# A change to a kernel

A Trainium2 kernel in raw Bass. Each change is traced through the code before it is run; then its result is given, and at the end why.

## The inputs

From the reference program:

~~~python
kernel_name = 'mk_gnn_resnorm_d2_gnn_r8_2a0757'
~~~

The reference program's inputs, by name, type and shape:

~~~text
x: float32 [12500, 128]
src: int32 [200000]
dst: int32 [200000]
edge_attr_128: float32 [200000, 128]
L0_gnn_W_l: float32 [128, 128]
L0_gnn_W_r: float32 [128, 128]
L0_gnn_att: float32 [4, 32]
L0_gnn_bias: float32 [128]
L0_gnn_ln_gamma: float32 [128]
L0_gnn_ln_beta: float32 [128]
L1_gnn_W1: float32 [128, 128]
L1_gnn_b1: float32 [128]
L1_gnn_W2: float32 [128, 128]
L1_gnn_b2: float32 [128]
~~~

## The kernel

This version passes the check below. Parts that the changes do not touch are left out, as marked.

~~~python
from contextlib import ExitStack
import concourse.bass as bass
from concourse import mybir
F32 = mybir.dt.float32
I32 = mybir.dt.int32
ALU = mybir.AluOpType
ACT = mybir.ActivationFunctionType
AX = mybir.AxisListType
P = 128
D = 128
H = 4
C = D // H
T = 8
G = P * T
U = 4
UP = 10
R = 5
HC = C + 1
WC = H * HC + H
NA = 48
DW = D + H
PITCH = 144
# ... lines 23 to 26 left out
LAST = 2
REAL = 12500
SPAN = 2 * P
# ... lines 30 to 36 stand in the diff
    def __add__(self, n):
        return Group(self.j, self.c + n, self.u)
    def times(self, a, b=0):
        return a * self.c + b if self.j is None else self.j * (self.u * a) + (a * self.c + b)
    def use(self, a, b, ring=U):
        at = a * (self.c // ring) + b
        return at if self.j is None else self.j * (a * (self.u // ring)) + at
    def at_least(self, n):
        return self.j is not None or self.c >= n
def node_loop(eng, pairs, stages):
    def steps(j, numbers):
        for c in numbers:
            for stage, lag in stages:
                if j is not None or 0 <= c - lag < pairs:
                    stage(Group(j, c - lag, UP))
    steps(None, range(UP))
    with eng.Fori(0, pairs // UP - 1) as j:
# ... lines 54 to 71 stand in the diff
    def part(j, steps, last):
        held, used = [], 0
        for table, width, lag, limit in wants:
            lo, hi = max(steps[0] - lag, 0), min(last - lag, limit)
            n = max(hi - lo, 0) * width
            while len(pool) < used + n:
                pool.append(eng.alloc_register(f"{tag}_{len(pool)}"))
            regs, used = pool[used:used + n], used + n
            if n:
                eng.load(regs, table[0:1, bass.ds(lo * width if j is None else j * (U * width) + lo * width, n)])
            held.append((lo, width, regs))
        def near(k, g):
            lo, width, regs = held[k]
            return regs[(g.c - lo) * width:(g.c - lo + 1) * width]
        for c in steps:
            step(Group(j, c), near)
# ... lines 88 to 96 left out
def wait_alone(eng, waits, sem, value):
    eng.wait_ge(sem, value)
    eng.sem_inc(waits, 1)
class Chain:
    def __init__(self, eng, sem):
        self.eng, self.sem, self.base, self.n = eng, sem, 0, 0
    def at(self, base, n=0):
        self.base, self.n = base, n
    def mark(self, ins):
        self.n += 1
        ins.then_inc(self.sem, 1)
    def link(self, ins):
        self.mark(ins)
        self.eng.wait_ge(self.sem, self.base + self.n)
# ... lines 111 to 117 stand in the diff
    tiles_of_last = -(-last_edges // P)
    def tiles(g):
        return tiles_of_last if g.j is None and g.c == groups - 1 else T
    ctx = ExitStack()
    with ctx:
        def sb(name, shape, dt=F32):
            return ctx.enter_context(nc.sbuf_tensor(name, shape, dt))
        def pb(name, shape):
            return ctx.enter_context(nc.psum_tensor(name, shape, F32))
        xl_table = nc.dram_tensor("xl_table", (nodes, DW), F32, kind="Internal").ap()
# ... lines 128 to 131 left out
        rows = [sb(f"rows{s}", [P, T, PITCH]) for s in range(U)]
        ident = sb("ident", [P, P])
        iota_i = sb("iota_i", [P, P], I32)
        node_row = sb("node_row", [P, P])
        ids_i = sb("ids_i", [P, blocks], I32)
        node_id = sb("node_id", [P, blocks])
        w_lr = sb("w_lr", [P, 2 * D + H])
# ... lines 139 to 154 left out
        starts = sb("starts", [1, groups + EXTRA + 2], I32)
        spots = groups // U + LAST
        homes = sb("homes", [1, spots + 2], I32)
# ... lines 158 to 164 stand in the diff
        xr_more = sb("xr_more", [P, D])
        node_of = [sb(f"node_of{s}", [P, G]) for s in range(2)]
        edge_of = [sb(f"edge_of{s}", [P, T, P]) for s in range(2)]
        relu_h = [sb(f"relu_h{s}", [P, T, D]) for s in range(2)]
        prod = sb("prod", [P, T, D])
        wmsg = [sb(f"wmsg{s}", [P, T, WC]) for s in range(2)]
# ... lines 171 to 182 left out
        ph = [pb(f"ph{s}", [P, T, D]) for s in range(2)]
        pT1, pT2 = pb("pT1", [P, 512]), pb("pT2", [P, 512])
        pA = [pb(f"pA{s}", [P, 512]) for s in range(2)]
# ... lines 186 to 193 left out
        back = pT1[:, 3 * P:3 * P + 2 * H]
        weights = by_head(pT1[:, 2 * P:2 * P + H * T])
        near_row = pT2[:, T * NA:T * NA + P]
        pick = pA[1][0:1, 256:256 + WC]
        pens_across = pA[0][0:H, 256:256 + 2 * P]
        lr_bank = [t[:, :, :].rearrange("p t d -> p (t d)").rearrange("p (b k) -> p b k", b=2) for t in ph]
        firsts_bank = pA[0][:, 0:groups]
        pool_waits, pe_waits, v_waits, sp_waits, act_waits = (
            nc.alloc_semaphore(n) for n in ("pool_waits", "pe_waits", "v_waits", "sp_waits", "act_waits"))
        sems = {}
        def S(name):
            if name not in sems:
                sems[name] = nc.alloc_semaphore(name)
            return sems[name]
# ... lines 208 to 218 left out
        sums_blocks = sums_table[0:nodes, :].rearrange("(j q p b) k -> j p q b k", q=UP, b=2, p=P)
        def slots(t, width=D):
            flat = t[:, 0:G].bitcast(F32) if t in dst_row else \
# ... lines 222 to 227 stand in the diff
        ring_w = (slots(edge_of[0], DW) + slots(edge_of[1], DW))[0:R]
        ring_c = (slots(node_of[0]) + slots(node_of[1]))[0:R]
# ... lines 230 to 233 left out
        xr_pair, e_self_pair, sums_pair = split(xr[:, 0:blocks, :]), split(e_self), split(sums)
# ... lines 235 to 239 left out
        with nc.Block() as block:
            @block.sync
# ... lines 242 to 247 stand in the diff
                    s = q.c % (2 * R)
# ... lines 249 to 257 stand in the diff
                        sp.wait_ge(S("xr_ready"), q.times(1, 1))
                        sp.dma_start(xr_rows[:, bass.ds(q.times(1, 1 - R), R), :], xr_of[:, bass.ds(q.times(1, 1 - R), R), :])\
# ... lines 260 to 262 left out
            def _(pool):
                pool.memset(ident[:, :], 0.0).then_inc(S("ident0"), 1)
                pool.wait_ge(S("ident0"), 1)
                pool.affine_select(out=ident[:, :], in_=ident[:, :], compare_op=ALU.not_equal, fill=1.0,
                                   base=0, pattern=[[-1, P]], channel_multiplier=1).then_inc(S("ident_ready"), 1)
                pool.iota(iota_i[:, :], pattern=[[1, P]], base=0, channel_multiplier=0).then_inc(S("iota_ready"), 1)
# ... lines 269 to 286 left out
                link(pool.memset(att_heads[:, :], 0.0))
# ... lines 288 to 298 stand in the diff
                def across(q):
                    pe.wait_ge(S(f"x_in{q.c % (2 * R)}"), q.use(16, 16, 2 * R))
                    if q.at_least(2):
                        pe.wait_ge(S("xT_ready"), q.times(1, -1))
                    for b in range(2):
                        ins = pe.transpose((pT1, pT2)[q.c % 2][:, b * P:(b + 1) * P], ring_x[q.c % (2 * R)][:, b, :],
                                           ident[:, :])
                    ins.then_inc(S("x_taken"), 1)
                def product(q):
                    pe.wait_ge(S("xT_ready"), q.times(1, 1))
# ... lines 309 to 314 left out
                    for b in range(2):
                        ins = pe.matmul(lr_bank[q.c % 2][:, b, 0:DW + D], ring_a[q.c % R][:, b, :], w_lr[:, :],
# ... lines 317 to 323 left out
            def _(act):
# ... lines 325 to 329 left out
                ends = a["dst"][1:1 + groups * G].rearrange("(o g e) -> o g e", o=1, e=G)
# ... lines 331 to 336 left out
                for first in range(real, nodes, P):
                    n = min(P, nodes - first)
                    act.dma_start(x1_table[first:first + n, :], win[0:n, 0:D]).then_inc(S("pad_out"), 16)
                def copy_xT(q):
                    act.wait_ge(S("x_taken"), q.times(1, 1))
                    pT = (pT1, pT2)[q.c % 2]
                    act.activation(ring_a[q.c % R], pT[:, 0:2 * P].rearrange("p (b n) -> p b n", b=2), ACT.Copy)\
                       .then_inc(S("xT_ready"), 1)
                def copy_out(q):
                    s = q.c % R
# ... lines 347 to 353 stand in the diff
                node_loop(act, pairs, [(copy_xT, 0), (copy_out, 1)])
# ... lines 355 to 357 left out
            def _(v):
                done = 0
                def link(ins):
                    nonlocal done
                    done += 1
                    ins.then_inc(S("node_chain"), 1)
                    v.wait_ge(S("node_chain"), done)
# ... lines 365 to 385 left out
                def hidden_self(q):
# ... lines 387 to 390 left out
                    v.tensor_tensor(h_self, ring_w[q.c % R][:, :, 0:D], r, ALU.add).then_inc(S("self_added"), 1)
# ... lines 392 to 399 left out
                span_counts = spans[:, :].rearrange("o (g k) -> o g k", k=2)[:, :, 1]
# ... lines 401 to 407 stand in the diff
            if "xl" in tables:
                for s in range(R):
                    eng.wait_ge(S(f"xl_out{s}"), 16 * (pairs // R))
        SET = 1864
        room = sums[:, :, :].rearrange("p b k -> p (b k)")
        msets = room[:, 3 * groups * T:3 * groups * T + (1 + LAST) * SET].rearrange("p (f w) -> p f w", w=SET)
        at_x, at_xl, at_sums, at_pair, at_tmp, at_stat = 0, 256, 520, 792, 808, 816
        at_agg, at_self, at_norm, at_out = 840, 1096, 1352, 1608
        def piece(k, at, width=2 * D):
# ... lines 417 to 426 left out
        def at_rows(table, eng, start, width):
            at = eng.snap(start, min_val=0, max_val=nodes - SPAN)
            return bass.AP(table.tensor, at * width, [[2 * width, P], [1, 2 * width]])
        def load_rows(eng, start, k, landed):
            for at, table, width in ((at_x, a["x"], D), (at_xl, xl_table, DW), (at_pair + 2 * H, e_table, H)):
                eng.dma_start(piece(k, at, 2 * width), at_rows(table, eng, start, width)).then_inc(S(landed), 16)
        def stats_at(k0, k1):
            return msets[:, k0:k1, at_stat:at_stat + 24].rearrange("p f (b s) -> p f b s", b=2)
# ... lines 435 to 441 stand in the diff
        def left_over(eng, tag, body, left, size, span=None):
            n, n16 = eng.alloc_register(f"{tag}_n"), eng.alloc_register(f"{tag}_n16")
# ... lines 444 to 452 left out
        def add_up(pe, bank, parts):
            for k, part in enumerate(parts):
                ins = pe.matmul(bank, ident[:, :], part, start=(k == 0), stop=(k == len(parts) - 1))
# ... lines 456 to 466 left out
        def scaled(act, k, of, bank):
            st = piece(k, at_stat, 24).rearrange("p (b s) -> p b s", b=2)
            for b in range(2):
                ins = act.activation(in_two(of)[:, b, :], in_two(bank)[:, b, :], ACT.Identity,
# ... lines 471 to 478 left out
        def weights_in(v, k0, k1, link):
            su, pair = sums_of(k0, k1), pair_of_weights(k0, k1)
            n = k1 - k0
# ... lines 482 to 488 stand in the diff
        def weights_out(v, k0, k1, link):
            su, pair = sums_of(k0, k1), pair_of_weights(k0, k1)
            n = k1 - k0
            den = su[:, :, :, 0:H * HC].rearrange("p f b (h k) -> p f b h k", k=HC)[:, :, :, :, C]
            by_node = lambda t: t.rearrange("p f (b h) -> p f b h", b=2)
# ... lines 494 to 523 left out
        def refine(v, k0, k1, tag, n):
# ... lines 525 to 531 left out
            v.scalar_tensor_tensor(guess, square, 1.5, guess, ALU.add, ALU.mult).then_inc(S(f"{tag}_root"), 1)
# ... lines 533 to 536 left out
        def load_group(sp, g):
            s, n = g.c % U, tiles(g)
            sp.wait_ge(S("dst_taken0"), g.times(1, 1))
            sp.dma_start(dst_near[s][:, 0:n + 2], bass.AP(a["dst"].tensor, g.times(G), [[n, P], [1, n + 2]]))\
              .then_inc(S(f"near_in0{s}"), 16)
# ... lines 542 to 549 stand in the diff
            @block.sync
# ... lines 551 to 556 stand in the diff
                def step(g, near):
                    if g.j is None and g.c >= groups:
                        return
                    if merge_phase(g) == 3:
                        m = merge_of(g)
                        sp.load([home], homes[0:1, bass.ds(m.times(1), 1)])
                        wait_alone(sp, sp_waits, S("e_out"), 16)
                        wait_alone(sp, sp_waits, S("m_residual"), m.times(1, 1))
                        load_rows(sp, home, 0, "m_rows_in")
                    s = g.c % U
                    span = near(g)
                    if g.at_least(1):
                        sp.dma_start(xr_win[s][:, :], window(span[0])).then_inc(S(f"xr_in{s}"), 16)
                    else:
                        load_group(sp, g)
                        load_group(sp, g + 1)
                        sp.wait_ge(S("xr_out"), 16 * len(range(0, pairs, UP)))
                        sp.dma_start(xr_win[s][:, :], xr_table[0:P, :]).then_inc(S(f"xr_in{s}"), 16)
                        for q in range(R, pairs, UP):
                            sp.dma_start(xr_rows[:, q:q + R, :], xr_of[:, q:q + R, :]).then_inc(S("xr_out"), 16)
                        tables_stored(sp, ("xr", "xl"))
                    sp.reg_mov(base, span[0])
                    def further():
                        sp.reg_add(base, base, P)
                        sp.reg_add(n_more, n_more, 1)
                        wait_alone(sp, sp_waits, S("xr_more_used"), sp.snap(n_more, min_val=1, max_val=1 << 20))
                        sp.dma_start(xr_more[:, :], window(base)).then_inc(S("xr_more_in"), 16)
                    further_windows(sp, n, span, further)
                    if not g.at_least(1):
# ... lines 586 to 619 stand in the diff
                                                 ("pe_n", "pe_n_hide", "pe_n_in", "pe_n_sum", "pe_n_win"))
                for r in (n_hide, n_in, n_sum, n_win):
                    pe.reg_mov(r, 0)
                count = lambda r: pe.snap(r, min_val=1, max_val=1 << 20)
                pe.sem_inc(S("xr_more_used"), 1)
                pe.sem_inc(S("node_more_used"), 1)
# ... lines 626 to 637 stand in the diff
                    def product(xr_of, one_hot, stop):
                        by_tile = one_hot.rearrange("n (t p) -> n t p", t=T)
                        return [pe.matmul(h[:, k:min(k + 4, tiles(g)), :], xr_of[:, :], by_tile[:, k:min(k + 4, tiles(g)), :],
                                          start=False, stop=stop) for k in range(0, tiles(g), 4)]
                    def further():
                        pe.reg_add(n_hide, n_hide, 1)
                        pe.reg_add(n_in, n_in, 16)
                        wait_alone(pe, pe_waits, S("node_more_made"), count(n_hide))
                        pe.wait_ge(S("xr_more_in"), count(n_in))
                        product(xr_more, node_more, False)[-1].then_inc(S("xr_more_used"), 1)
                        wait_alone(pe, pe_waits, S("xr_more_used"), count(n_hide) + 1)
# ... lines 649 to 667 left out
                def sum_up(g, span):
# ... lines 669 to 684 left out
                    ins = visit(0)
                    if not (g.j is None and g.c + 2 >= groups):
                        ins = turn_pens(g + 2)
                    ins.then_inc(S("summed"), 1)
                def pick_last(g):
                    wait_alone(pe, pe_waits, S("win_ready"), count(n_win))
# ... lines 691 to 694 left out
                    pe.wait_ge(S("m_agg"), m.times(1, 1))
                    combine(pe, k).then_inc(S("m_added"), 1)
# ... lines 697 to 704 stand in the diff
                        pe.matmul(ph[0][:, 0, :], ident[:, :], ident[:, :], start=True, stop=True)
                def step(g, near):
                    more = not (g.j is None and g.c >= groups)
                    beyond = not (g.j is None and g.c + 1 >= groups)
                    if not g.at_least(1):
# ... lines 710 to 715 stand in the diff
                    if more:
                        pe.wait_ge(S("run_ready"), g.times(1, 1))
                        run_h = by_head(run, tiles(g))
                        pe.transpose(pT1[0:H, 0:P], run_h[:, :, tiles(g) - 1], ident[:, :])
                        pe.transpose(pT1[0:H, P:2 * P], run_h[:, :, 0], ident[:, :]).then_inc(S("ends_across"), 1)
# ... lines 721 to 724 left out
                    if more:
                        wait_alone(pe, pe_waits, S("carry_ready"), g.times(1, 1))
# ... lines 727 to 892 left out
            def _(v):
# ... lines 894 to 897 left out
                count = lambda r: v.snap(r, min_val=1, max_val=1 << 20)
# ... lines 899 to 908 stand in the diff
                    v.memset(limits, -float(real))
# ... lines 910 to 918 left out
                    v.sem_inc(S("homes_made"), 1)
# ... lines 920 to 938 left out
                def further_one_hots(g, span):
                    s = g.c % U
                    first, to = first_node[:, s:s + 1], tiles(g) * P
                    ids = dst_row[s][:, 1:1 + to].rearrange("n (p t) -> n p t", t=tiles(g))
                    def further():
# ... lines 944 to 946 left out
                        v.tensor_scalar(first, first, float(P), None, ALU.add).then_inc(S("more_chain"), 1)
                        v.wait_ge(S("more_chain"), count(n_hide))
                        v.tensor_scalar(in_tiles(node_more, tiles(g)), ids, first, None, ALU.is_equal).then_inc(S("node_more_made"), 1)
# ... lines 950 to 955 left out
                def prepare(g):
# ... lines 957 to 964 stand in the diff
                     .then_inc(S("pens_made"), 1)
                def maxima(g):
# ... lines 967 to 973 stand in the diff
                                                   ALU.add, ALU.max))
# ... lines 975 to 984 stand in the diff
                    if g.at_least(1):
# ... lines 986 to 1000 left out
                def edge_one_hot(g, span):
# ... lines 1002 to 1005 left out
                    one_hot = lambda k: v.tensor_tensor(edge_of[k][:, 0:n_of, :], dst_rel[:, 0:n_of].unsqueeze(2).to_broadcast([P, n_of, P]),
# ... lines 1007 to 1017 left out
                def shift(g):
# ... lines 1019 to 1032 left out
                     .then_inc(S("shifted_ready"), 1)
                    wait_alone(v, v_waits, S("shifted_ready"), g.times(1, 1))
# ... lines 1035 to 1046 stand in the diff
                        weighted(v, k).then_inc(S("m_agg"), 1)
                def merge_stats(m, k, tag):
# ... lines 1049 to 1053 left out
                def merge_root(m, k0, k1, tag):
                    refine(v, k0, k1, tag, m.times(1, 1)).then_inc(S(f"{tag}_offset"), 1)
# ... lines 1056 to 1059 left out
                def clear_neighbours(m):
                    n = (blocks + 1) * P - m.c * clear if m.j is None else clear
                    v.tensor_copy(neigh_t[:, bass.ds(m.times(clear), min(n, clear))], zero[:, :].to_broadcast([P, min(n, clear)]))
                def step(g, near):
# ... lines 1064 to 1074 stand in the diff
                    if not (g.j is None and g.c + 1 >= groups):
                        further_one_hots(g + 1, near(g + 1))
                    if g.at_least(1):
                        carry(last)
                    if more:
                        across(g)
                    if not (g.j is None and g.c + 2 >= groups):
                        first_of(g + 2)
                    if g.at_least(1):
                        edge_one_hot(last, near(last))
                    if not (g.j is None and g.c + 1 >= groups):
                        prepare(g + 1)
                    if more:
                        shift(g)
                    phase, m = merge_phase(g), merge_of(g)
                    if phase == 1:
                        merge_in(m, 0, 1)
                    if phase == 2:
                        merge_stats(m, 0, "m_a")
                    if phase == 3:
                        merge_gamma(m, 0)
                        clear_neighbours(m)
                    if phase == 4:
                        merge_stats(m, 0, "m_b")
                    if more:
                        weigh(g)
                    if phase == 1:
                        merge_weigh(m, 0, 1)
                    if phase == 2:
                        merge_root(m, 0, 1, "m_a")
                    if phase == 4:
                        merge_root(m, 0, 1, "m_b")
# ... lines 1107 to 1202 left out
                    def link(ins):
                        links[0] += 1
                        ins.then_inc(S(f"rest_link{links[0]}"), 1)
                        wait_alone(v, v_waits, S(f"rest_link{links[0]}"), n())
# ... lines 1207 to 1240 left out
        last = groups - 1
# ... lines 1242 to 1249 left out
        def out_rows(eng, start):
            at = eng.snap(start, min_val=0, max_val=nodes - P)
            return bass.AP(out.tensor, at * D, [[D, P], [1, D]])
        with nc.Block() as block:
            @block.sync
            def _(sp):
# ... lines 1256 to 1260 left out
                def rows_of(start):
                    at = sp.snap(start, min_val=0, max_val=nodes - P)
                    return bass.AP(x1_table.tensor, at * D, [[D, P], [1, D]])
                def load(g):
# ... lines 1265 to 1271 stand in the diff
                        sp.dma_start(attr[s][p:p + parts, 0:w, :].rearrange("p t d -> p (t d)"), src).then_inc(S(f"attr_in{s}"), 16)
# ... lines 1273 to 1275 left out
                def step(g, near):
                    if in_range(g, groups):
                        load(g)
                    if in_range(g + -2, windows):
                        load_window(g + -2, near(0, g + -2)[0])
# ... lines 1281 to 1293 left out
            def _(pool):
# ... lines 1295 to 1301 stand in the diff
                        wait_alone(pool, pool_waits, S(f"src_in1{s}"), j * 16 + 16)
                        gather(s, T)
                for s in range(U):
                    wait_alone(pool, pool_waits, S(f"src_in1{s}"), 16 * (groups // U))
                    gather(s, tiles(Group(None, groups - U + s)))
            @block.tensor
            def _(pe):
                n, n_sum = pe.alloc_register("pe1_n"), pe.alloc_register("pe1_n_sum")
                pe.reg_mov(n_sum, 0)
                pe.sem_inc(S("neigh_summed"), U)
                def visit(bank, s, one_hot, n, parts=(0, 1)):
                    for k in parts:
                        m = rows[s][:, :, 0:D] if k else attr[s]
                        for t in range(n):
                            ins = pe.matmul(bank, m[:, t, :], one_hot[:, t, :], start=(k == 0 and t == 0),
# ... lines 1317 to 1368 left out
                def step(g, near):
                    if g.j is None and g.c == last - 1:
                        sum_attr(g)
                        across(g)
                        up(g + -1)
                        down(g + -2)
                        sum_rows(g, near(0, g))
                        down(g + -1)
                    elif g.j is None and g.c == last:
                        across(g)
                        sum_attr(g)
                        up(g + -1)
                        sum_rows(g, near(0, g))
                    else:
                        for stage, lag in ((across, 0), (up, 1), (down, 2)):
                            if in_range(g + -lag, windows):
                                stage(g + -lag)
                        if in_range(g, groups):
                            sum_group(g, near(0, g))
# ... lines 1388 to 1426 left out
                def step(g, near):
                    root_first = tail_place(g + -1) == 0
                    if root_first:
                        take_root(g + -1)
                    if in_range(g, windows):
                        add_b1(g)
                    if in_range(g + -1, windows):
                        if not root_first:
                            take_root(g + -1)
                        finish(g + -1, near(0, g + -1)[0])
# ... lines 1437 to 1520 left out
                def step(g, near):
                    past = g.c - last if g.j is None else -1
                    if in_range(g, groups):
                        mark(g)
                    if past == 2:
                        return
                    if in_range(g + -2, windows):
                        leaky(g + -2)
                    if past <= 0 and in_range(g + -3, windows):
                        stats(g + -3)
                        invert(g + -3)
                    if in_range(g + -LAG, groups):
                        add(g + -LAG, near(1, g + -LAG))
                    if in_range(g + -1, windows):
                        h_in(g + -1, near(2, g + -1)[0])
                    if past == 0:
                        stats(g + -2)
                    if in_range(g, groups):
                        mark_further(g, near(0, g))
                    if past == 0:
                        invert(g + -2)
                    if past == 1:
                        leaky(g + -1)
                        for k in (g + -2, g + -1):
                            stats(k)
                            invert(k)
# ... lines 1547 to 1569 left out
    src, dst = np.asarray(inputs["src"]), np.asarray(inputs["dst"])
    n, edges = x.shape[0], src.shape[0]
    blocks = -(-(n + 1) // (2 * UP * P)) * 2 * UP
    groups = -(-edges // (U * G)) * U
# ... lines 1574 to 1593 left out
~~~

## The check

Each version is built for the chip and then run in the instruction-level simulator with its race detector on. The run must end, and the outputs must be finite and agree with the reference within bounds. A version can fail by a data race, a semaphore race, a deadlock, NaN or inf, wrong values, a read of memory that it has not written, or a refusal by the build. The simulator fills memory that was never written with NaN and refuses most reads of bytes that still belong to an earlier tile.

## Change 1, to the kernel above

~~~diff
--- before.py
+++ after.py
@@ -30,7 +30,7 @@
 LAG = 1
 BACK = 3
 TAIL = 3
-AHEAD = 3
+RING = 2 * U
 class Group:
     def __init__(self, j, c, u=U):
         self.j, self.c, self.u = j, c, u
@@ -54,18 +54,22 @@
         steps(j, range(UP, 2 * UP))
     steps(None, range(pairs, pairs + max(lag for _, lag in stages)))
 def sweep(eng, groups, step, ends=None, layer=0, back=1):
-    def part(tag, j, first, steps, lo, n):
+    pool = []
+    def part(j, first, steps, lo, n):
         regs = []
         if ends is not None:
-            regs = [eng.alloc_register(f"ends{layer}_{tag}_{k}") for k in range(2 * n)]
-            eng.load(regs, ends[0:1, bass.ds(2 * first if j is None else j * (2 * U), 2 * n)])
+            while len(pool) < 2 * n:
+                pool.append(eng.alloc_register(f"ends{layer}_{len(pool)}"))
+            regs = pool[0:2 * n]
+            eng.load(regs, ends[0:1, bass.ds(2 * first if j is None else j * (2 * RING), 2 * n)])
         for c in steps:
-            step(Group(j, c), lambda g: (regs[2 * (g.c - lo)], regs[2 * (g.c - lo) + 1]))
-    part("head", None, 0, range(back), 0, max(2, back))
-    with eng.Fori(0, groups // U - 1) as j:
-        part("body", j, 0, range(back, U + back), 0, U + max(2, back))
-    base = groups - U
-    part("tail", None, base, range(base + back, groups + back), base, U)
+            step(Group(j, c, RING), lambda g: (regs[2 * (g.c - lo)], regs[2 * (g.c - lo) + 1]))
+    loops = (groups - back - (RING - 1)) // RING
+    done = RING * loops
+    part(None, 0, range(back), 0, max(2, back))
+    with eng.Fori(0, loops) as j:
+        part(j, 0, range(back, RING + back), 0, RING + max(2, back))
+    part(None, done, range(done + back, groups + back), done, groups - done)
 def walk(eng, tag, groups, step, back, extra=0, wants=(), unrolled=0):
     loops = (groups - back) // U - unrolled
     pool = []
@@ -111,7 +115,7 @@
 def build(nc, a, out, edges, groups, blocks):
     nodes, real = blocks * P, REAL
     pairs = blocks // 2
-    assert groups % U == 0 and groups > U and pairs % UP == 0 and pairs > UP
+    assert groups % U == 0 and groups > 2 * RING and (groups - U) % RING == 0 and pairs % UP == 0 and pairs > UP
     assert nodes - 2 * UP * P <= real <= nodes - SPAN
     assert edges % T == 0 and 0 < groups * G - edges < G
     last_edges = edges - (groups - 1) * G
@@ -158,7 +162,7 @@
         xr = sb("xr", [P, blocks + 1, D])
         sums = sb("sums", [P, blocks, WC])
         e_self = sb("e_self", [P, blocks, H])
-        src_idx = [sb(f"src_idx{s}", [P, T], I32) for s in range(U)]
+        src_idx = [sb(f"src_idx{s}", [P, T], I32) for s in range(RING)]
         dst_near = [sb(f"dst_near{s}", [P, T + 2], I32) for s in range(U)]
         dst_row = [sb(f"dst_row{s}", [P, G + T], I32) for s in range(U)]
         xr_win = [sb(f"xr_win{s}", [P, D]) for s in range(U)]
@@ -222,6 +226,13 @@
                 t[:, :, :].rearrange("p t d -> p (t d)") if len(t.shape) == 3 else t[:, :]
             return [flat[:, k:k + 2 * width].rearrange("p (b d) -> p b d", b=2)
                     for k in range(0, G - 2 * width + 1, 2 * width)]
+        assert U * PITCH <= 3 * groups
+        pre_rows = sums[:, :, :].rearrange("p b k -> p (b k)")[:, 0:U * T * PITCH].rearrange("p (s t k) -> p s t k", s=U, t=T)
+        rows_of_slot = [t[:, :, :] for t in rows] + [pre_rows[:, s] for s in range(U)]
+        pre_pairs = [(g, t) for g in range(U) for t in range(0, T, 2)]
+        pre_x = [relu_h[1][:, t:t + 2, :] for t in range(0, T, 2)]
+        def row_slot(g):
+            return (g.c + U) % RING
         row_slots = slots(rows[0]) + slots(rows[1]) + slots(rows[2]) + slots(rows[3])
         ring_x, ring_a = row_slots[0:2 * R], row_slots[2 * R:3 * R]
         ring_b = (slots(edge_of[0]) + slots(edge_of[1]))[0:R]
@@ -242,6 +253,11 @@
             def _(sp):
                 for t, n in ((w_lr[:, 0:D], "W_l"), (w_lr[:, DW:DW + D], "W_r")):
                     sp.dma_start(t, a[n]).then_inc(S("products_in"), 16)
+                def load_numbers(k):
+                    sp.dma_start(src_idx[k][:, :], bass.AP(a["src"].tensor, k * G, [[T, P], [1, T]]))\
+                      .then_inc(S(f"src_in0{k}"), 16)
+                for k in range(U):
+                    load_numbers(k)
                 def load(q):
                     if q.at_least(2 * R):
                         sp.wait_ge(S("x_taken"), q.times(1, 1 - 2 * R))
@@ -249,9 +265,9 @@
                     sp.dma_start(ring_x[s], x_pair[q.times(1)]).then_inc(S(f"x_in{s}"), 16)
                 def store(q):
                     s = q.c % R
-                    if q.j is None and q.c < AHEAD:
-                        sp.dma_start(src_idx[q.c][:, :], bass.AP(a["src"].tensor, q.c * G, [[T, P], [1, T]]))\
-                          .then_inc(S(f"src_in0{q.c}"), 16)
+                    if q.j is None and q.c < U // 2:
+                        load_numbers(U + 2 * q.c)
+                        load_numbers(U + 2 * q.c + 1)
                     sp.wait_ge(S("xl_ready"), q.times(1, 1))
                     sp.dma_start(xl_pair[q.times(1)], ring_w[s]).then_inc(S(f"xl_out{s}"), 16)
                     if s == R - 1 and q.c % UP < R:
@@ -288,11 +304,12 @@
                 for h in range(H):
                     link(pool.tensor_copy(att_heads[C * h:C * (h + 1), h:h + 1], att_col[C * h:C * (h + 1), :]))
                 pool.sem_inc(S("consts_made"), 1)
-                def add_linear(q):
-                    pool.wait_ge(S("self_summed"), q.times(1, 1))
-                    e_of = e_self_pair[:, q.times(1)]
-                    pool.tensor_tensor(e_of, e_of, ring_w[q.c % R][:, :, D:DW], ALU.add).then_inc(S("e_made"), 1)
-                node_loop(pool, pairs, [(add_linear, 0)])
+                for k in range(U):
+                    pool.wait_ge(S(f"src_in0{k}"), 16)
+                    for t in range(T):
+                        pool.indirect_dma_start(pre_rows[:, k, t, 0:D], None, a["x"][:, :],
+                                                bass.IndirectOffsetOnAxis(ap=src_idx[k][:, t:t + 1], axis=0))\
+                            .then_inc(S(f"gathered0{U + k}"), 16)
             @block.tensor
             def _(pe):
                 pe.wait_ge(S("ident_ready"), 1)
@@ -347,7 +364,7 @@
                     act.wait_ge(S("lr_ready"), q.times(1, 1))
                     if q.at_least(R):
                         act.wait_ge(S(f"xl_out{s}"), q.use(16, 0, R))
-                        act.wait_ge(S("e_made"), q.times(1, 1 - R))
+                        act.wait_ge(S("self_added"), q.times(1, 1 - R))
                     act.activation(ring_w[s], lr_bank[q.c % 2][:, :, 0:DW], ACT.Copy).then_inc(S("xl_ready"), 1)
                     act.activation(xr_pair[:, q.times(1)], lr_bank[q.c % 2][:, :, DW:DW + D], ACT.Copy)\
                        .then_inc(S("xr_ready"), 1)
@@ -401,7 +418,6 @@
                 v.tensor_scalar(span_counts, span_counts, 7, None, ALU.arith_shift_right)
                 v.wait_ge(S("first_spread"), 1)
                 v.tensor_copy(firsts[:, :], firsts_bank)
-                v.wait_ge(S("e_made"), pairs)
         def tables_stored(eng, tables):
             if "xr" in tables:
                 eng.wait_ge(S("xr_out"), 16 * (pairs // R))
@@ -435,7 +451,7 @@
         def merge_phase(g):
             return 0 if not g.at_least(1) else (g.c - 1) % U + 1
         def merge_of(g):
-            return Group(g.j, (g.c - 1) // U, 1)
+            return Group(g.j, (g.c - 1) // U, RING // U)
         act_last = []
         neigh_t = xr[:, :, :].rearrange("p b d -> p (b d)")
         clear = -(-((blocks + 1) * P) // (groups // U))
@@ -482,7 +498,9 @@
             den = su[:, :, :, 0:H * HC].rearrange("p f b (h k) -> p f b h k", k=HC)[:, :, :, :, C]
             by_node = lambda t: t.rearrange("p f (b h) -> p f b h", b=2)
             tmp, own, self_ = msets[:, k0:k1, at_tmp:at_tmp + 2 * H], pair[:, :, 0, :], pair[:, :, 1, :]
+            linear = msets[:, k0:k1, at_xl:at_xl + 2 * DW].rearrange("p f (b d) -> p f b d", b=2)[:, :, :, D:DW]
             link(v.tensor_scalar(by_node(tmp), den, 0.0, -BIG, ALU.is_le, ALU.mult))
+            link(v.tensor_tensor(by_node(self_), by_node(self_), linear, ALU.add))
             link(v.tensor_tensor(by_node(own), su[:, :, :, H * HC:WC], by_node(tmp), ALU.add))
             link(v.tensor_tensor(tmp, own, self_, ALU.max))
             return v.tensor_tensor(pair, pair, tmp.unsqueeze(2).to_broadcast([P, n, 2, 2 * H]), ALU.subtract)
@@ -542,8 +560,7 @@
             sp.dma_start(dst_row[s][:, 0:n * P + 2], bass.AP(a["dst"].tensor, g.times(G), [[0, P], [1, n * P + 2]]))\
               .then_inc(S(f"row_in0{s}"), 16)
         def load_sources(sp, g):
-            s, n = g.c % U, tiles(g)
-            sp.wait_ge(S("src_taken0"), g.times(1, 2))
+            s, n = g.c % RING, tiles(g)
             sp.dma_start(src_idx[s][:, 0:n], bass.AP(a["src"].tensor, g.times(G), [[n, P], [1, n]]))\
               .then_inc(S(f"src_in0{s}"), 16)
         with nc.Block() as block:
@@ -551,6 +568,8 @@
             def _(sp):
                 base, n, n_more, home = (sp.alloc_register(r) for r in ("sp_base", "sp_n", "sp_n_more", "sp_home"))
                 sp.reg_mov(n_more, 0)
+                for k in range(U):
+                    sp.wait_ge(S(f"gathered0{U + k}"), 16 * T)
                 def window(first):
                     rows_at = sp.snap(first, min_val=0, max_val=nodes - 1)
                     return bass.AP(xr_table.tensor, rows_at * D, [[D, P], [1, D]])
@@ -586,34 +605,33 @@
                         sp.wait_ge(S("homes_made"), 1)
                     elif not (g.j is None and g.c + 1 >= groups):
                         load_group(sp, g + 1)
-                    if g.at_least(1) and not (g.j is None and g.c + AHEAD - 1 >= groups):
-                        load_sources(sp, g + (AHEAD - 1))
+                    if g.at_least(1) and not (g.j is None and g.c + RING - 1 >= groups):
+                        load_sources(sp, g + (RING - 1))
                 sweep(sp, groups, step, spans)
                 last_homes = [sp.alloc_register(f"sp_home{k}") for k in range(LAST)]
                 sp.load(last_homes, homes[0:1, spots - LAST:spots])
                 for k in range(LAST):
                     load_rows(sp, last_homes[k], 1 + k, "last_rows_in")
                 for s in range(BACK):
-                    sp.wait_ge(S(f"rows_free0{s}"), groups // U + 1)
-                    sp.dma_start(src_idx[s][:, :], bass.AP(a["src"].tensor, s * G, [[T, P], [1, T]]))\
+                    sp.wait_ge(S(f"rows_free0{s}"), (groups - U) // RING + 1)
+                    sp.dma_start(src_idx[U + s][:, :], bass.AP(a["src"].tensor, s * G, [[T, P], [1, T]]))\
                       .then_inc(S(f"src_in1{s}"), 16)
             @block.gpsimd
             def _(pool):
                 tables_stored(pool, ("xl",))
-                def gather(s, n):
-                    for t in range(n):
-                        pool.indirect_dma_start(rows[s][:, t, 0:DW], None, xl_table[:, :],
-                                                bass.IndirectOffsetOnAxis(ap=src_idx[s][:, t:t + 1], axis=0))\
+                def gather(g):
+                    k, s = g.c % RING, row_slot(g)
+                    wait_alone(pool, pool_waits, S(f"src_in0{k}"), g.use(16, 16, RING))
+                    wait_alone(pool, pool_waits, S(f"rows_free0{s}"), (g + U).use(1, 0, RING))
+                    for t in range(tiles(g)):
+                        pool.indirect_dma_start(rows_of_slot[s][:, t, 0:DW], None, xl_table[:, :],
+                                                bass.IndirectOffsetOnAxis(ap=src_idx[k][:, t:t + 1], axis=0))\
                             .then_inc(S(f"gathered0{s}"), 16)
-                with pool.Fori(0, groups // U - 1) as j:
-                    for s in range(U):
-                        wait_alone(pool, pool_waits, S(f"src_in0{s}"), j * 16 + 16)
-                        wait_alone(pool, pool_waits, S(f"rows_free0{s}"), j + 1)
-                        gather(s, T)
-                for s in range(U):
-                    wait_alone(pool, pool_waits, S(f"src_in0{s}"), 16 * (groups // U))
-                    wait_alone(pool, pool_waits, S(f"rows_free0{s}"), groups // U)
-                    gather(s, tiles(Group(None, groups - U + s)))
+                with pool.Fori(0, (groups - U) // RING - 1) as j:
+                    for c in range(U, U + RING):
+                        gather(Group(j, c, RING))
+                for c in range(groups - RING, groups):
+                    gather(Group(None, c, RING))
             @block.tensor
             def _(pe):
                 n, n_hide, n_in, n_sum, n_win = (pe.alloc_register(r) for r in
@@ -626,12 +644,12 @@
                 pe.sem_inc(S("edge_more_used"), 1)
                 pe.sem_inc(S("m_residual"), 1)
                 def sources(g):
-                    s, h = g.c % U, ph[0]
-                    wait_alone(pe, pe_waits, S(f"gathered0{s}"), g.use(16 * T, 16 * tiles(g)))
+                    s, h = row_slot(g), ph[0]
+                    wait_alone(pe, pe_waits, S(f"gathered0{s}"), (g + U).use(16 * T, 16 * tiles(g) - (16 * T if s < U else 0), RING))
                     if g.at_least(1):
                         pe.wait_ge(S("relu_ready"), g.times(2, 0))
                     for t in range(tiles(g)):
-                        pe.matmul(h[:, t, :], rows[s][:, t, 0:D], ident[:, :], start=(t % 4 == 0), stop=False,
+                        pe.matmul(h[:, t, :], rows_of_slot[s][:, t, 0:D], ident[:, :], start=(t % 4 == 0), stop=False,
                                   is_transpose=True)
                 def targets(g, span):
                     s, h = g.c % U, ph[0]
@@ -697,8 +715,29 @@
                 def merge_residual(m, k):
                     pe.wait_ge(S("m_gamma"), m.times(1, 1))
                     residual(pe, k).then_inc(S("m_residual"), 1)
-                for _ in range(24):
-                    pe.matmul(pA[0][:, 0:P], ident[:, :], ident[:, :], start=True, stop=True)
+                def turn_pre(k):
+                    g, t = pre_pairs[k]
+                    if t == 0:
+                        pe.wait_ge(S(f"gathered0{U + g}"), 16 * T)
+                    if k >= 2:
+                        pe.wait_ge(S("xT_ready"), pairs + k - 1)
+                    for b in range(2):
+                        ins = pe.transpose((pT1, pT2)[k % 2][:, b * P:(b + 1) * P], pre_rows[:, g, t + b, 0:D], ident[:, :])
+                    ins.then_inc(S("x_taken"), 1)
+                def multiply_pre(k):
+                    pe.wait_ge(S("xT_ready"), pairs + k + 1)
+                    if k >= 2:
+                        pe.wait_ge(S("xl_ready"), pairs + k - 1)
+                    for b in range(2):
+                        ins = pe.matmul(lr_bank[k % 2][:, b, 0:DW], pre_x[k % len(pre_x)][:, b, :], w_lr[:, 0:DW],
+                                        start=True, stop=True)
+                    ins.then_inc(S("lr_ready"), 1)
+                for k in range(len(pre_pairs) + 1):
+                    if k < len(pre_pairs):
+                        turn_pre(k)
+                    if k >= 1:
+                        multiply_pre(k - 1)
+                pe.wait_ge(S("xl_ready"), pairs + len(pre_pairs))
                 pe.matmul(pA[1][:, 256:512], ident[:, :], w_lr[:, 0:256], start=True, stop=True)
                 def keep_going(n):
                     for _ in range(n):
@@ -710,6 +749,7 @@
                         turn_pens(g).then_inc(S("first_turned"), 1)
                         sources(g)
                         targets(g, near(g))
+                        pe.wait_ge(S("near_row_made"), 1)
                         attend(g)
                     if beyond:
                         sources(g + 1)
@@ -899,10 +939,17 @@
                 for s in range(U):
                     v.sem_inc(S(f"rows_free0{s}"), 1)
                 v.sem_inc(S("dst_taken0"), U)
-                v.sem_inc(S("src_taken0"), U)
                 soft = Chain(v, S("soft_chain"))
-                v.tensor_copy(near_row, node_row[:, :]).then_inc(S("near_row_made"), 1)
-                v.wait_ge(S("near_row_made"), 1)
+                def convert(first, last):
+                    for k in range(first, last):
+                        if k < len(pre_pairs):
+                            v.wait_ge(S("x_taken"), pairs + k + 1)
+                            v.tensor_copy(pre_x[k % len(pre_x)], (pT1, pT2)[k % 2][:, 0:2 * P].rearrange("p (b n) -> p b n", b=2))\
+                             .then_inc(S("xT_ready"), 1)
+                        if k >= 1:
+                            g, t = pre_pairs[k - 1]
+                            v.wait_ge(S("lr_ready"), pairs + k)
+                            v.tensor_copy(pre_rows[:, g, t:t + 2, 0:DW], lr_bank[(k - 1) % 2][:, :, 0:DW]).then_inc(S("xl_ready"), 1)
                 link = Chain(v, S("head_chain")).link
                 def homes_of_merges():
                     passed, limits, step_on = (prod[:, :, :].rearrange("p t d -> p (t d)")[0:1, k:k + spots] for k in (768, 832, 896))
@@ -957,8 +1004,7 @@
                     big, n = dst_big[g.c % 2], tiles(g)
                     v.wait_ge(S("big_made"), g.times(1, 1))
                     v.tensor_tensor(by_head(pens_of(g), n)[:, :, 1:n], big[:, 1:n].unsqueeze(1).to_broadcast([P, H, n - 1]),
-                                    big[:, 2:n + 1].unsqueeze(1).to_broadcast([P, H, n - 1]), ALU.subtract)\
-                     .then_inc(S("src_taken0"), 1)
+                                    big[:, 2:n + 1].unsqueeze(1).to_broadcast([P, H, n - 1]), ALU.subtract)
                     v.tensor_scalar(pen_first[g.c % 2][:, 0:n], big[:, 1:n + 1], big[:, 0:1], -1.0, ALU.subtract, ALU.mult)
                     v.tensor_scalar(pen_last[g.c % 2][:, 0:n], big[:, 1:n + 1], big[:, n + 1:n + 2], None, ALU.subtract)
                     v.tensor_tensor(is_last[g.c % 2][:, 0:n], big[:, 1:n + 1], big[:, 2:n + 2], ALU.not_equal)\
@@ -967,7 +1013,7 @@
                     soft.at(g.times(SOFT_LINKS))
                     v.wait_ge(S("products_ready"), g.times(1, 1))
                     pens, n = pens_of(g), tiles(g)
-                    linear = rows[g.c % U][:, 0:n, D:DW].rearrange("p t h -> p h t")
+                    linear = rows_of_slot[row_slot(g)][:, 0:n, D:DW].rearrange("p t h -> p h t")
                     v.tensor_tensor(by_head(logit, n), by_head(products, n), linear, ALU.add).then_inc(S("logits_made"), 1)
                     v.wait_ge(S("logits_made"), g.times(1, 1))
                     soft.link(v.tensor_tensor_scan(fwd[:, 0:H * n], pens[:, 0:H * n], logit[:, 0:H * n], -BIG,
@@ -975,10 +1021,10 @@
                     v.tensor_tensor_scan(run[:, 0:H * n][:, ::-1], pens[:, :0:-1], fwd[:, 0:H * n][:, ::-1], -BIG,
                                          ALU.add, ALU.max).then_inc(S("run_ready"), 1)
                 def weigh(g):
-                    s, w, n = g.c % U, wmsg[g.c % 2], tiles(g)
+                    s, w, n = row_slot(g), wmsg[g.c % 2], tiles(g)
                     heads = w[:, 0:n, 0:H * HC].rearrange("p t (h k) -> p t h k", k=HC)
                     v.wait_ge(S("weights_ready"), g.times(1, 1))
-                    v.tensor_tensor(heads[:, :, :, 0:C], rows[s][:, 0:n, 0:D].rearrange("p t (h c) -> p t h c", h=H),
+                    v.tensor_tensor(heads[:, :, :, 0:C], rows_of_slot[s][:, 0:n, 0:D].rearrange("p t (h c) -> p t h c", h=H),
                                     weights[:, :, 0:n].rearrange("p h t -> p t h").unsqueeze(3).to_broadcast([P, n, H, C]), ALU.mult)\
                      .then_inc(S(f"rows_free0{s}"), 1)
                 def carry(g):
@@ -1035,12 +1081,12 @@
                     assert soft.n == SOFT_LINKS
                 merging = Chain(v, S("merge_chain"))
                 def merge_in(m, k0, k1):
-                    merging.at(m.times(7))
+                    merging.at(m.times(8))
                     wait_alone(v, v_waits, S("m_rows_in"), m.times(48, 48))
                     v.wait_ge(S("m_sums_in"), m.times(16, 16 * (k1 - k0)))
                     weights_in(v, k0, k1, merging.link).then_inc(S("m_exp_in"), 1)
                 def merge_weigh(m, k0, k1):
-                    merging.at(m.times(7), 3)
+                    merging.at(m.times(8), 4)
                     v.wait_ge(S("m_exp"), m.times(1, 1))
                     weights_out(v, k0, k1, merging.link)
                     for k in range(k0, k1):
@@ -1064,11 +1110,17 @@
                     last = g + -1
                     more = not (g.j is None and g.c >= groups)
                     if not g.at_least(1):
+                        half = len(pre_pairs) // 2
+                        convert(0, half + 1)
                         prepare(g)
                         first_of(g)
+                        convert(half + 1, half + 5)
                         homes_of_merges()
                         first_of(g + 1)
+                        convert(half + 5, 2 * half + 1)
                         starts_of_steps()
+                        v.tensor_copy(near_row, node_row[:, :]).then_inc(S("near_row_made"), 1)
+                        v.wait_ge(S("near_row_made"), 1)
                         further_one_hots(g, near(g))
                     if more:
                         maxima(g)
@@ -1265,7 +1317,7 @@
                     s, n = g.c % U, tiles(g)
                     sp.wait_ge(S("neigh_summed"), g.times(1, 1))
                     if g.at_least(BACK):
-                        sp.dma_start(src_idx[s][:, 0:n], bass.AP(a["src"].tensor, g.times(G), [[n, P], [1, n]]))\
+                        sp.dma_start(src_idx[U + s][:, 0:n], bass.AP(a["src"].tensor, g.times(G), [[n, P], [1, n]]))\
                           .then_inc(S(f"src_in1{s}"), 16)
                     for p, parts, w in [(0, P, T)] if n == T else shares_of_last:
                         src = bass.AP(a["edge_attr"].tensor, g.times(G * D, p * n * D), [[n * D, parts], [1, w * D]])
@@ -1295,7 +1347,7 @@
                 def gather(s, n):
                     for t in range(n):
                         pool.indirect_dma_start(rows[s][:, t, 0:D], None, x1_table[:, :],
-                                                bass.IndirectOffsetOnAxis(ap=src_idx[s][:, t:t + 1], axis=0))\
+                                                bass.IndirectOffsetOnAxis(ap=src_idx[U + s][:, t:t + 1], axis=0))\
                             .then_inc(S(f"gathered1{s}"), 16)
                 with pool.Fori(0, groups // U - 1) as j:
                     for s in range(U):
~~~

### Trace

1. Hunks in order.
 - `AHEAD` gives way to `RING = 8`. `sweep` unrolls by 8, with a pooled register set and a longer tail.
 - Asserts change. `src_idx` gets 8 slots. `pre_rows` (4 groups inside `sums`), `rows_of_slot`, `pre_x` (in `relu_h[1]`) and `row_slot` are new.
 - First block: sync loads eight index tiles. Pool drops `add_linear` and gathers x rows of groups 0..3. Act waits `self_added`. The `e_made` waits go.
 - Merges: `merge_of` unit 2, one more link in `weights_in`, bases 7→8.
 - Second block: sync and pool use ring 8; sync and Vector lose `src_taken0`. PE and Vector turn, multiply and store the pre rows. `near_row` moves later.
 - Layer 1 uses `src_idx[U + s]`.

2. Sizes. 12500 real nodes with `blocks` a multiple of 20 give blocks=100, pairs=50, nodes=12800. `sums` has 100·136=13600 floats per partition. `pre_rows` takes 4·8·144=4608. `U * PITCH <= 3 * groups` means groups ≥ 192 and puts `pre_rows` below `msets`, which starts at 24·groups. `msets` needs 5592 floats, so groups ≤ 333. The edge count of 200000 gives 196 groups, which satisfies every assert and serves as the example. Whether hidden lines keep data in the low part of `sums` is not shown. SBUF growth is four `[P, T]` int tiles, 128 bytes.

3. `sweep`, groups=196, back=1: loops=(196-1-7)//8=23, done=184. Head is group 0. Body j=0..22 with c=1..8 reaches 184. Tail is 185..196. Body registers cover 10 groups; at c=8, `near(g + 1)` reads indices 18 and 19 of 20. Tail covers 12 groups; at c=196, `near(last)` reads index 11. Slots mod 4 and mod 2 are unaffected, because j steps 8 groups. `use` with ring 4 multiplies j by 8//4=2, which is correct.
 `merge_of` gives (c-1)//4 in {0,1} plus 2j in the body, and 46..48 in the tail. `clear_neighbours` at m=48 has 12928-48·264=256 left, a positive count.

4. Gathers. Group 4 uses index slot 4, waits 16, row slot 0, `rows_free00` ≥ 1 (the initial increment). Group 8: index slot 0, waits 32, row slot 4, `rows_free04` ≥ 1, which is `weigh(0)`. Group 12: slot 0, ≥ 2, which is initial plus `weigh(4)`. The loop has 23 trips, groups 4..187, then 188..195. Group 188 waits 16·23+16=384, and slot 4 has had 24 loads: equal. PE: group 0 waits 128 on slot 4, group 4 waits 128+128-128=128 on slot 0, group 8 waits 256. Group 195 (slot 7) waits 24·128 plus its own share. All agree.

5. Can an index tile be overwritten while its gather reads it, now that `src_taken0` is gone? At sync step g, group g+7 goes into slot g-1 mod 8. For g=1..4 the first lines wait `gathered0{U + k}` at `16 * T`, so the pre gathers are over. For g=5, slot 4 belongs to `gather(4)`. Before it, `load_group(sp, g + 1)` waits `dst_taken0` ≥ 7, that is four initial increments plus groups 0, 1, 2. The incrementing line is left out.
 If group 2's increment sits in `edge_one_hot(last)`, it comes at Vector step 3 after `across(3)`. By its name that takes `ends_across`, which PE signals at step 3 after `sources(4)` has waited for the full gather. That chain covers slot g-1 exactly, for every g from 5 on. An increment placed well earlier would break it. The printed structure fits the first reading, since `dst_rel` is consumed in `edge_one_hot`. No fault is shown, but this is the weakest place.

6. Pre rows, counts. At the second block's start `x_taken`, `xT_ready`, `lr_ready` and `xl_ready` stand at 50, one per pair. PE issues turn 0, turn 1, multiply 0, turn 2 (needs `xT_ready` 51), multiply 1 (52), turn 3 (52). Vector: k=0 waits `x_taken` 51 and makes 51; k=1 waits 52, makes 52, then waits `lr_ready` 51 and makes `xl_ready` 51. Multiply 2 waits `xl_ready` 51. `convert` covers 0..8, 9..12, 13..16, and k=16 only stores pair 15. PE finally waits `xl_ready` 66. There is no cycle among these.
 Between the converts stand `prepare`, `first_of` and `homes_of_merges`. Could one wait on PE work behind the pre loop? `prepare` needs the sync loads, which wait for Pool's first-block gathers and for Vector's initial `dst_taken0` increments. `turn_pens` waits in the other direction. The bodies of `first_of` and `homes_of_merges` are mostly left out; nothing printed shows such a wait.

7. Pre rows, memory. `pre_x[k % 4]` is rewritten after `x_taken` for turn k; that turn follows multiply k-2 on PE, and the Trainium skill (TensorE) states that matmuls start and complete in program order. So multiply k-4 is finished. Each `pT` bank is turned again only after convert k-2, each `lr_bank` after store k-2, so PE and Vector never share a bank. The product writes 132 columns in each 2 KiB bank. Reading PSUM with one Vector input is legal. The store fills 0:DW, including columns D:DW, before `sources(0)` and `maxima(0)` read them. `weigh(0)` comes after PE's `xl_ready` wait and `products_ready`, so Vector's own read is ordered by semaphores. The weights are the same `w_lr[:, 0:DW]` as in the table product.

8. `near_row` lies in `pT2` columns 384..511. It is written after all turns were consumed. PE meanwhile writes `pA` and `ph`, and waits `near_row_made` before `attend`. A later start flag clears bits, not data (the Trainium skill, PSUM). This closes.

9. Removal of `add_linear`. Act rewrites `ring_w[s]` after `xl_out` and `self_added`; Vector's sum is now the only other printed reader. Is `e_self` complete before its table store? Vector wrote it in the first block, and the store's counter `e_out` is waited for in the second. The block end must order this, as it does for `span_counts`, which sync loads as registers with no printed semaphore. The waits on `e_made` that are printed all disappear with its increments.
 The linear term returns in `weights_in`. `load_rows` brings 2·132 floats to `at_xl` 256..519; the last four of each half are the linear part. `self_` is eight floats as two nodes by four heads, so the shapes agree. The wait on 48 covers all three loads. Links: den, linear, own, max are four, so `merging.at(m.times(8), 4)` follows. This loading reaches the last merges too, through the same `load_rows`. `rest_link` counts itself.

10. Layer 1. Sync waits `rows_free0{s}` ≥ 192//8+1=25: initial plus groups 4+s through 188+s, 24 of them. Those groups also used index slot 4+s last, so the reload of `src_idx[U + s]` is ordered. Slot 7 is reloaded only in the later block.

11. Semaphores grow by about a dozen names; the total cannot be formed from the printed lines.

12. Weighing: counts, slots and bank order close wherever printed. The riskiest access is the reload of `src_idx` without `src_taken0`; the wait in `load_group` on `dst_taken0` closes it through `ends_across` and `sources`, provided the hidden increment stands where `edge_one_hot` suggests. Hidden use of the low part of `sums` is the other reserve, a data race if it exists and nothing orders it. The forecast is a pass.

Verdict before the run: it passes the check (chance of passing: 73 in 100).

### Result

The version passed the check. It also gave the right result on a Trainium2 chip.

## Why change 1 passed

A near version failed with a data race:

~~~text
PsumBankConflict: PSUM bank conflict (core 0): PE WRITE(pT2) and the earlier DVE WRITE(pT2) both use PSUM bank 5, partitions 0-31, and nothing orders them: the earlier instruction is DVE instruction #225 and engine PE is only synchronized with DVE instructions through #215.
Prior Instruction I-6931 : DVE TensorCopy wait:S[head_chain]>=13 out=[dt.float32@pT2_set+384:[[512, 128], [1, 128]]] in=[dt.float32@node_row_set:[[128, 128], [1, 128]]]  update:S[near_row_made]++1
[cut]
~~~

From that version to this one:

~~~diff
--- before.py
+++ after.py
@@ -266,6 +266,7 @@
                 def store(q):
                     s = q.c % R
-                    if q.j is None and q.c < U:
-                        load_numbers(U + q.c)
+                    if q.j is None and q.c < U // 2:
+                        load_numbers(U + 2 * q.c)
+                        load_numbers(U + 2 * q.c + 1)
                     sp.wait_ge(S("xl_ready"), q.times(1, 1))
                     sp.dma_start(xl_pair[q.times(1)], ring_w[s]).then_inc(S(f"xl_out{s}"), 16)
@@ -749,4 +750,5 @@
                         sources(g)
                         targets(g, near(g))
+                        pe.wait_ge(S("near_row_made"), 1)
                         attend(g)
                     if beyond:
~~~

The place most easily broken is PSUM bank `pT2`. The change turns pre rows into `(pT1, pT2)[k % 2]` on PE and moves Vector's `v.tensor_copy(near_row, node_row[:, :])`, which writes `pT2` from column 384, behind the converts and `starts_of_steps()`. Turns and copy are ordered: Vector's `convert` has waited for every `x_taken` before the copy issues. PE's next use of that bank was not ordered after the copy.

In the near version the message names DVE's copy, with update `near_row_made`, and a PE write to `pT2` in bank 5. It says PE is synchronized with DVE only through #215, while the copy is #225. The differing line is `pe.wait_ge(S("near_row_made"), 1)` before `attend(g)`. The message does not print the PE instruction; likely it is the first one of `attend(0)`, whose body is left out.

With the wait, the copy's completion increment precedes `attend(0)`. The message reports two engines in one bank and quadrant with nothing to order them; the Trainium skill (PSUM) states that such accesses collide even at disjoint columns. Before the change the copy stood at Vector's start, followed by its own wait, so PE's waits on later Vector work likely covered it; the PE waits that come before `attend(0)` are left out.

The other hunk, two `load_numbers` per `store`, is not tied to this message.

The trace in hindsight. The forecast was right. Step 8 decided it: it names `near_row` in `pT2`, the earlier turns and PE's `near_row_made` wait before `attend`. Its remark on start flags concerns accumulation bits; the hazard was bank sharing. Step 12 ranked the `src_idx` reload as riskiest; the near run shows the bank was the place that broke. The 23 trips, 384 on slot 4, 25 for `rows_free0{s}`, `xl_ready` 66 and four merge links recount correctly, with 196 groups taken as an example. Step 5 rested on the left-out `dst_taken0` line, step 6 on left-out bodies, step 2 on unseen uses of `sums`, step 11 on an unformed total. The pass settles these for the simulator; the chip run gave the right result.

To carry over. When a change moves a Vector write into a PSUM bank that PE also uses, find PE's next write to that bank and a wait that orders it after the moved Vector write, even where the columns differ.
